# A change to a kernel

A Trainium2 kernel in raw Bass. Each change is traced through the code before it is run; then its result is given, and at the end why.

## The inputs

From the reference program:

~~~python
kernel_name = 'mk_vit_tower_d1_tok_img512_r4_b1c55b'
~~~

The reference program's inputs, by name, type and shape:

~~~text
x: float32 [64, 3, 224, 224]
L0_tok_W: float32 [128, 2352]
L0_tok_b: float32 [128]
L0_tok_class_token: float32 [1, 128]
L0_tok_pos_embed: float32 [65, 128]
L0_attn_Wx: float32 [512, 128]
L0_attn_bx: float32 [512]
L0_attn_Wfx: float32 [512, 128]
L0_attn_bfx: float32 [512]
L0_attn_Wslice: float32 [32, 64]
L0_attn_bslice: float32 [32]
L0_attn_Wq: float32 [64, 64]
L0_attn_Wk: float32 [64, 64]
L0_attn_Wv: float32 [64, 64]
L0_attn_Wout: float32 [128, 512]
L0_attn_bout: float32 [128]
L0_attn_temperature: float32 [1, 8, 1, 1]
L0_ffn_Wq: float32 [128, 128]
L0_ffn_bq: float32 [128]
L0_ffn_Wk: float32 [128, 128]
L0_ffn_bk: float32 [128]
L0_ffn_Wv: float32 [128, 128]
L0_ffn_bv: float32 [128]
L0_ffn_Wo: float32 [128, 128]
L0_ffn_bo: float32 [128]
L0_ffn_g1: float32 [128]
L0_ffn_beta1: float32 [128]
L0_ffn_g2: float32 [128]
L0_ffn_beta2: float32 [128]
L0_ffn_Wg: float32 [128, 8]
L0_ffn_bg: float32 [8]
L0_ffn_W1: float32 [8, 128, 512]
L0_ffn_b1: float32 [8, 512]
L0_ffn_W2: float32 [8, 512, 128]
L0_ffn_b2: float32 [8, 128]
~~~

## The kernel

This version passes the check below. Parts that the changes do not touch are left out, as marked.

~~~python
import concourse.bass as bass
from concourse import mybir
from contextlib import ExitStack
def vit_tower_kernel(nc, x, tok_w, tok_b, tok_cls, tok_pos,
                     wx, bx, wfx, bfx, wslice, bslice, wq, wk, wv, wout, bout, temp,
                     f_wq, f_bq, f_wk, f_bk, f_wv, f_bv, f_wo, f_bo, g1, beta1, g2, beta2,
                     wg, bg, w1, b1, w2, b2, out):
    fp32 = mybir.dt.float32
    int32 = mybir.dt.int32
    uint32 = mybir.dt.uint32
    ALU = mybir.AluOpType
    ACT = mybir.ActivationFunctionType
    AX = mybir.AxisListType.X
    B, C, IMG, _ = x.shape
    D = tok_w.shape[0]
    S = tok_pos.shape[0]
    NP = 8
    PS = IMG // NP
    NPP = NP * NP
    GI = 4
    G = B // GI
    R = GI * S
    H, M = temp.shape[1], wslice.shape[0]
    DH = wslice.shape[1]
    HH = H // 4
    Q = GI * HH
    DH2 = D // H
    E, _, HID = w1.shape
    HC = HID // D
    TAIL = PS // (C + 1)
    STEPS = PS - TAIL
    assert C == 3 and STEPS == C * TAIL and 4 * M == 128 and D == 128
    T128 = 128
    NT = (B * S) // T128 + E
    EPS = 1e-5
    UNITS = 2 * GI
    UH = H // 2
    UW = UH * S
    VW = DH2 + 1
    T_SLOT = [2, 2, 2, 3, 3, 3, 3, 3]
    T_FIRST = [0, 1, 1, 2, 2, 2, 1, 3]
# ... lines 42 to 44 left out
    LAST = G + 7
    RW = D + 4
    REG = -(-(B * S) // T128) * T128 + T128
    NONE = E * REG
    BLANK = 2 * E * T128
    ctx = ExitStack()
    with ctx:
        def sb(name, shape, dt=fp32):
            return ctx.enter_context(nc.sbuf_tensor(name, shape, dt))
        def ps(name, cols=512):
            return ctx.enter_context(nc.psum_tensor(name, [128, cols], fp32))
        def sem(name):
            return ctx.enter_context(nc.semaphore(name))
        xs_dram = nc.dram_tensor("rows_by_expert", (E * REG + E * T128, RW), fp32, kind="Internal").ap()
        blank_dram = nc.dram_tensor("blank_rows", (E * T128, RW), fp32, kind="Internal").ap()
        h_dram = nc.dram_tensor("h_rows", (B * S + BLANK, D), fp32, kind="Internal").ap()
        XCOLS = GI * NP * IMG
# ... lines 62 to 71 left out
        hT_all = sb("hT_all", [D, G, R])
        ident = sb("ident", [128, 128])
# ... lines 74 to 80 left out
        w_log = sb("w_log", [D, H * M])
        w_stp = sb("w_stp", [D, H, 2 * DH])
        woutT = sb("woutT", [128, 4, D])
        bout_col = sb("bout_col", [D, 1])
        wq_aug = sb("wq_aug", [D, D])
        wk_aug = sb("wk_aug", [D, D])
        wv_aug = sb("wv_aug", [D, D])
# ... lines 88 to 145 left out
        ps_a2 = ps("ps_a2", 1024)
        ps_a3 = ps("ps_a3")
        ps_f = ps("ps_f")
        ps_s = ps("ps_s")
        ps_e = ps("ps_e")
        s_ld = [sem(f"weights_loaded{k}") for k in range(8)]
# ... lines 152 to 154 left out
        s_dve0 = sem("setup_dve")
        s_pool0 = sem("setup_pool")
        s_pe0 = sem("setup_pe")
# ... lines 158 to 165 left out
        s_hT = sem("tokens_transposed")
        s_hTc = sem("tokens_transposed_kept")
# ... lines 168 to 251 left out
        NTH = -(-(B * S) // T128)
        NR = 4
# ... lines 254 to 261 left out
        NJ = NT // 4 + 1
# ... lines 263 to 305 left out
        s_out = sem("out_stored")
        def tile_bodies(eng, body, last=NT):
            for k in range(8):
                body(k, k // 4, k % 4)
            with eng.Fori(2, last // 4, 1) as j:
                for q in range(4):
                    body(j * 4 + q, j, q)
            for k in range(last // 4 * 4, NT + 4):
                body(k, k // 4, k % 4)
        def tile(k, lag):
            return 0 <= k - lag < NT if isinstance(k, int) else True
        def entry(t, k):
            return t[0:1, k:k + 1] if isinstance(k, int) else t[0:1, bass.ds(k, 1)]
        PACK = 4
        def tile_experts(eng, table, lag):
            held = {}
            def expert(k, j, q):
                if q == 0:
                    held[0] = eng.value_load(entry(table, j), min_val=0, max_val=E ** PACK - 1)
                if not tile(k, lag):
                    return None
                return (held[0] // E ** q) % E
            return expert
        block = ctx.enter_context(nc.Block())
        def upto(eng, s, per, g, k=None):
            n = g * per + (per if k is None else k)
            if isinstance(g, int) and n <= 0:
                return
            eng.wait_ge(s, n)
        def bodies(eng, body, end=G, start=0):
            for i in range(start, LOOP0):
                body(i, i // 2, i % 2)
            with eng.Fori(LOOP0 // 2, end // 2, 1) as j:
                for p in range(2):
                    body(j * 2 + p, j, p)
            for i in range(end, LAST):
                body(i, i // 2, i % 2)
        def part(t, g, n):
            return t[:, g * n:(g + 1) * n] if isinstance(g, int) else t[:, bass.ds(g * n, n)]
        def on(i, lag):
            return 0 <= i - lag < G if isinstance(i, int) else True
        DVE0 = {}
        n = 0
        for name in ("pad_zero", "wpad", "aug1", "aug2", "aug3", "wx1", "wx2", "wfx1", "wfx2", "wslT", "idA",
                     "pos", "cls", "itemp", "wlog", "wstp", "wout", "wvo", "negk", "wqa", "wqs", "wka", "wva"):
            n += 1
            DVE0[name] = n
        PE0 = {name: k + 1 for k, name in enumerate(("wslT", "A", "pos", "wlog", "wstp", "wout", "wvo"))}
        TB = (STEPS + 3) // 4
        wtok_nat = xbuf[1][:, 0:C * PS * PS]
        assert C * PS * PS == tok_w.shape[1]
        wpad = xbuf[1][:, C * PS * PS:C * PS * PS + STEPS * 128]
        hT_cols = hT_all[:, :, :].rearrange("p g r -> p (g r)")
        blank = [hT_cols[:, c0:c0 + E * RW].rearrange("p (e n) -> p e n", e=E) for c0 in (7 * R, 7 * R + E * RW)]
        wx_nat = x_all[0:DH, 3 * H:4 * H, :]
        wfx_nat = x_all[0:DH, 0:H, :]
        wout_nat = hT_all[:, 0:2, 0:256].rearrange("p a n -> p a n")
        wq_nat = x_all[0:DH, H, 0:DH]
        wk_nat = x_all[0:DH, H, DH:2 * DH]
        wv2 = kT[:, 0, 0:2 * DH]
        wout_raw = km[:, :, :, :].rearrange("p a h n -> p (a h n)")[:, 0:4 * D]
        wsl_nat = x_all[0:M, H + 2, 0:DH]
        wslT = x_all[0:DH, H + 3, 0:M]
# ... lines 369 to 375 left out
        itemp = hT_all[:, 3, H:2 * H]
        cls_col = hT_all[:, 3, 2 * H:2 * H + 1]
        neg_keep = hT_all[:, 3, 2 * H + 1:2 * H + 2]
        lastq = hT_all[:, 4, 0:D]
        lastk = hT_all[:, 5, 0:D]
        lastv = hT_all[:, 6, 0:D]
        natq = hT_all[:, 4, D:2 * D]
        natk = hT_all[:, 5, D:2 * D]
        natv = hT_all[:, 6, D:2 * D]
        def row(a, n=128):
            return a.rearrange("(o n) -> o n", o=1).broadcast_to([n, a.shape[0]])
        def image_of(p, b):
            return xbuf[p][:, b * NP * IMG:(b + 1) * NP * IMG]
        def load_pixels(eng, g, p, zeroed=None):
            if not isinstance(g, int) or g >= 2:
                upto(eng, s_tok, 1, g - 2)
            for b in range(GI):
                if zeroed is not None:
                    eng.wait_ge(*zeroed[b])
                for c in range(C):
                    src = x[bass.ds(g * GI + b, 1), c, :, :].rearrange("o h w -> (o h) w") if not isinstance(g, int) \
                        else x[g * GI + b, c, :, :]
                    dst = image_of(p, b)[32 * c:32 * c + PS, :].rearrange("p (a w) -> p a w", a=NP)
                    eng.dma_start(dst, src.rearrange("(a y) w -> y a w", y=PS)).then_inc(s_x[p], 16)
        def blank_rows(eng, experts):
            eng.wait_ge(s_padi, 1)
            for e in experts:
                first = eng.value_load(entry(pad_i, e), min_val=0, max_val=NONE)
                eng.dma_start(xs_dram[bass.ds(first, T128), :], blank_dram[e * T128:(e + 1) * T128, :]).then_inc(s_pads, 16)
        def sp_tail(sp):
# ... lines 406 to 410 left out
            def load(k, j, q):
                first = sp.value_load(entry(tr_i, k), min_val=0, max_val=NONE + (E - 1) * T128)
                upto(sp, s_xtP, 1, k - NR)
                upto(sp, s_xb, 1, k - NR)
                sp.dma_start(xt[:, q, :], xs_dram[bass.ds(first, T128), :]).then_inc(s_xt[q], 16)
            for k in range(3):
                load(k, 0, k)
            def body(k, j, q):
                if not isinstance(k, int) or k + 3 < NT:
                    load(k + 3, j, (q + 3) % NR)
# ... lines 421 to 425 left out
        def pool_pause(n):
            upto(nc.gpsimd, s_pause, 1, n - 1)
            nc.gpsimd.tensor_tensor(pool_pause_out[:, :], ones[0:1, 0:1], ones[0:1, 0:1], ALU.add).then_inc(s_pause, 1)
        def pool_tail(pool):
            for p in range(2):
                pool.wait_ge(s_hst[p], 16 * (G // 2))
            pool.wait_ge(s_pads, 16 * (E + 4))
            def body(k, j, q):
                if tile(k, 4):
                    upto(pool, s_z, 1, k - 4)
                    upto(pool, s_ix, 1, k - 4)
                    pool_pause(G + k - 4)
                    pool.indirect_dma_start(h_dram, bass.IndirectOffsetOnAxis(ap=idx[:, q:q + 1], axis=0),
                                            zb[:, q, :], None, compute_op=ALU.add).then_inc(s_zadd[q], 16)
                if tile(k, 3):
                    t, a = k - 3, (q + 1) % 2
                    upto(pool, s_mc, 3, t)
                    nc.gpsimd.tensor_tensor(rs_m[:, a:a + 1], ve_m[:, a:a + 1], mhalf[:, 0:1], ALU.pow).then_inc(s_mr, 1)
            tile_bodies(pool, body)
        def pe_tail(pe):
            pe.wait_ge(s_moew, 64)
            upto(pe, s_base, 1, G - 1)
            nc.tensor.transpose(ps_a1[:, 0:E * HC], b1_nat, ident[0:E * HC, 0:E * HC]).then_inc(s_b1p, 1)
            pe.wait_ge(s_pk, 1)
            expert = tile_experts(pe, pk_w2, 2)
            ps_x = (ps_s, ps_e)
            ps_y = (ps_a3, ps_f)
            def body(k, j, q):
                a, o_ = q % 2, (q + 1) % 2
                ed = expert(k, j, q)
                if tile(k, 1):
                    upto(pe, s_xtT, 1, k - 1)
                    upto(pe, s_w1c, 1, k - 1)
                    upto(pe, s_gl, 1, k - 3)
                    for c in range(HC):
                        c0 = o_ * HID + c * 128
                        mm = nc.tensor.matmul(ps_a2[:, c0:c0 + 128], w1c[:, o_, c * 128:(c + 1) * 128], xtT[:, o_, :],
                                              start=True, stop=True)
                    mm.then_inc(s_w1, 1)
                if tile(k, 0):
                    pe.wait_ge(s_xt[q], (j + 1) * 16)
                    upto(pe, s_xtT, 1, k - 2)
                    nc.tensor.transpose(ps_x[a][:, 0:D], xt[:, q, 0:D], ident[:, :]).then_inc(s_xtP, 1)
                if tile(k, 2):
                    upto(pe, s_gl, 1, k - 2)
                    upto(pe, s_rz, 1, k - 4)
                    for c in range(HC):
                        mm = nc.tensor.matmul(ps_y[a][:, 0:D], hbT[:, a, c, :],
                                              w2_sb[:, bass.ds(ed, 1), c, :].rearrange("p o n -> p (o n)"),
                                              start=(c == 0), stop=(c == HC - 1))
                    mm.then_inc(s_w2, 1)
            tile_bodies(pe, body)
        def act_tail(act):
            blank_rows(act, range(4, E))
            act.preload_act_table(ACT.Gelu)
            ps_x = (ps_s, ps_e)
            def body(k, j, q):
                a, o_ = q % 2, (q + 1) % 2
                if tile(k, 0):
                    upto(act, s_xtP, 1, k)
                    upto(act, s_w1, 1, k - 2)
                    nc.scalar.activation(xtT[:, a, :], ps_x[a][:, 0:D], ACT.Copy).then_inc(s_xtT, 1)
                if tile(k, 1):
                    upto(act, s_w1, 1, k - 1)
                    upto(act, s_w2, 1, k - 3)
                    for c in range(HC):
                        c0 = o_ * HID + c * 128
                        g = nc.scalar.activation(hbT[:, o_, c, :], ps_a2[:, c0:c0 + 128], ACT.Gelu,
                                                 bias=w1c[:, o_, HID + c:HID + c + 1])
                    g.then_inc(s_gl, 1)
            tile_bodies(act, body)
        RC = {name: k + 1 for k, name in enumerate((
            "pad", "cnt", "cmp", "nt", "ntc", "step", "le", "te", "lew", "row", "row2", "tef", "pk1", "pk1s", "pk2", "pk2s", "pki"))}
        def dve_tail(dve):
            v = nc.vector
            done = [0]
            def step(ins, name):
                done[0] += 1
                assert RC[name] == done[0], name
                ins.then_inc(s_rc, 1)
                dve.wait_ge(s_rc, done[0])
# ... lines 507 to 514 left out
            step(v.tensor_scalar(step_e[:, :], nt[:, :], -float(T128), float(REG), ALU.mult, ALU.add), "step")
# ... lines 516 to 535 left out
            ps_y = (ps_a3, ps_f)
            def body(k, j, q):
                a, o_ = q % 2, (q + 1) % 2
                ea = expert(k, j, q)
                z = tile(k, 4)
                if tile(k, 0):
                    upto(dve, s_w1, 1, k - 2)
                    upto(dve, s_gl, 1, k - 2)
                    upto(dve, s_w1c, 1, k - 1)
                    v.memset(pause[:, 1:2], 0.0)
                    v.tensor_copy(w1c[:, a, :], w1_sb[:, bass.ds(ea, 1), :].rearrange("p o n -> p (o n)")).then_inc(s_w1c, 1)
                if tile(k, 3):
                    t, d = k - 3, (q + 1) % NR
                    if not isinstance(k, int) or t >= NR:
                        dve.wait_ge(s_zadd[d], 16 * (t // NR if isinstance(k, int) else (j if q == 3 else j - 1)))
                    upto(dve, s_w2, 1, t)
                    upto(dve, s_xb, 1, t)
                    v.tensor_tensor(zb[:, d, :], xb[:, d, :], ps_y[o_][:, 0:D], ALU.add).then_inc(s_rz, 1)
                    v.tensor_copy(idx[:, d:d + 1], idf[:, d:d + 1]).then_inc(s_ix, 1)
                if tile(k, 0):
                    dve.wait_ge(s_xt[q], (j + 1) * 16)
                    v.tensor_copy(idf[:, q:q + 1], xt[:, q, D:D + 1])
                    v.tensor_tensor(xb[:, q, :], xt[:, q, 0:D], b2_bc[:, bass.ds(ea, 1), :].rearrange("p o n -> p (o n)"),
                                    ALU.add).then_inc(s_xb, 1)
                if tile(k, 3):
                    upto(dve, s_rz, 1, t)
                    v.bn_stats(st_m[:, :], zb[:, d, :]).then_inc(s_mc, 1)
                if z:
                    v.scalar_tensor_tensor(zb[:, q, :], zb[:, q, :], mv_m[:, a, 0:1], g2_bc[:, :], ALU.subtract, ALU.mult)\
                        .then_inc(s_mn, 1)
                if tile(k, 3):
                    upto(dve, s_mc, 3, t, 1)
                    v.memset(pause[:, 0:1], 0.0)
                    v.bn_aggr(mv_m[:, o_, :], st_m[:, :]).then_inc(s_mc, 1)
                if z:
                    upto(dve, s_mr, 1, k - 4)
                    upto(dve, s_mn, 1, k - 4)
                    v.scalar_tensor_tensor(zb[:, q, :], zb[:, q, :], rs_m[:, a:a + 1], beta2_bc[:, :], ALU.mult, ALU.add)\
                        .then_inc(s_z, 1)
                if tile(k, 3):
                    upto(dve, s_mc, 3, t, 2)
                    v.tensor_scalar(ve_m[:, o_:o_ + 1], mv_m[:, o_, 1:2], EPS, None, ALU.add).then_inc(s_mc, 1)
            tile_bodies(dve, body)
        @block.sync
        def _(sp):
            sp.dma_start(wtok_nat, tok_w).then_inc(s_ld[0], 16)
            sp.dma_start(pos_nat, tok_pos).then_inc(s_ld[1], 16)
            sp.dma_start(cls_col, tok_cls.rearrange("o n -> n o")).then_inc(s_ld[1], 16)
            sp.dma_start(b_tok[:, :], tok_b.rearrange("(n o) -> n o", o=1)).then_inc(s_ld[1], 16)
            load_pixels(sp, 0, 0, ((s_xzd, 1), (s_xzd, 2), (s_xz, 1), (s_xz, 2)))
            for nat, last, wd, bd_ in ((natq, lastq, f_wq, f_bq), (natk, lastk, f_wk, f_bk), (natv, lastv, f_wv, f_bv)):
                sp.dma_start(nat[0:D - 1, :], wd[0:D - 1, :]).then_inc(s_ld[5], 16)
                sp.dma_start(nat[D - 1:D, :], row(bd_, 1)).then_inc(s_ld[5], 16)
                sp.dma_start(last, wd[D - 1:D, :].broadcast_to([D, D])).then_inc(s_ld[5], 16)
            sp.dma_start(wo_sb[:, :], f_wo).then_inc(s_ld[6], 16)
            sp.dma_start(wg_sb[:, :], wg).then_inc(s_ld[6], 16)
            sp.dma_start(bo_bc[:, :], row(f_bo, S)).then_inc(s_ld[7], 16)
            sp.dma_start(g1_bc[:, :], row(g1, S)).then_inc(s_ld[7], 16)
            sp.dma_start(beta1_bc[:, :], row(beta1, S)).then_inc(s_ld[7], 16)
            sp.dma_start(bg_bc[:, :], row(bg, S)).then_inc(s_ld[7], 16)
            sp.dma_start(g2_bc[:, :], row(g2)).then_inc(s_ld[7], 16)
            sp.dma_start(beta2_bc[:, :], row(beta2)).then_inc(s_ld[7], 16)
            sp.wait_ge(s_padt, 5)
            for k, dst in enumerate((blank_dram, xs_dram[NONE:NONE + E * T128, :])):
                first = B * S + k * E * T128
                sp.dma_start(dst.rearrange("(e p) n -> p e n", p=T128), blank[k]).then_inc(s_pads, 16)
                sp.dma_start(h_dram[first:first + E * T128, :].rearrange("(e p) n -> p e n", p=T128), blank[k][:, :, 0:D])\
                  .then_inc(s_pads, 16)
            load_pixels(sp, 1, 1, tuple((s_xz, 3 + b) for b in range(GI)))
            def body(i, j, p):
                if on(i, 0) and (not isinstance(i, int) or i + 2 < G):
                    load_pixels(sp, i + 2, p)
                if on(i, 3):
                    g = i - 3
                    upto(sp, s_h2, 1, g)
                    dst = h_dram[bass.ds(g * R, R), :] if not isinstance(g, int) else h_dram[g * R:(g + 1) * R, :]
                    sp.dma_start(dst.rearrange("(b s) d -> s b d", s=S), h2[:, 1 - p, :, :]).then_inc(s_hst[1 - p], 16)
            bodies(sp, body, G - 2)
            upto(sp, s_tok, 1, G - 1)
            sp.dma_start(w1_sb[:, :, 0:HID], w1.rearrange("e c n -> c e n")).then_inc(s_moew, 16)
            sp.dma_start(w2_sb, w2.rearrange("e (c p) n -> p e c n", p=D)).then_inc(s_moew, 16)
            sp.dma_start(b1_nat, b1.rearrange("e (c n) -> (e c) n", c=HC)).then_inc(s_moew, 16)
            sp.dma_start(b2_bc, b2.rearrange("(o e) n -> o e n", o=1).broadcast_to([128, E, D])).then_inc(s_moew, 16)
            sp_tail(sp)
        @block.gpsimd
        def _(pool):
            nc.gpsimd.memset(ident[:, :], 0.0).then_inc(s_pool0, 1)
            pool.wait_ge(s_pool0, 1)
            nc.gpsimd.affine_select(out=ident[:, :], in_=ident[:, :], compare_op=ALU.not_equal, fill=1.0,
# ... lines 625 to 668 left out
            def rstd(name, s_chain, s_r, g):
                _, _, ve, rs = lnb[name]
                upto(pool, s_chain, 3, g)
                nc.gpsimd.tensor_tensor(rs[0:S, :], ve[0:S, :], mhalf[0:S, :], ALU.pow).then_inc(s_r, 1)
            def masked_k(g, u, p):
                b, hf = u // 2, u % 2
                upto(pool, s_s2p, UNITS, g, u - 1)
                kv = kT[:, p, b * S:(b + 1) * S].unsqueeze(1).broadcast_to([D, UH, S])
                mv = head_mask[:, hf * UH:(hf + 1) * UH].unsqueeze(2).broadcast_to([D, UH, S])
                nc.gpsimd.tensor_tensor(km[:, u % 2, :, :], kv, mv, ALU.mult).then_inc(s_km, 1)
            def body(i, j, p):
                g1, f1, f2, f3, f4 = i - 1, i - 4, i - 5, i - 6, i - 7
                A1, F1, F2, F3, F4 = (on(i, k) for k in (1, 4, 5, 6, 7))
                def masks(*units):
                    if F2:
                        for u in units:
                            masked_k(f2, u, 1 - p)
                if F2:
                    upto(pool, s_k, 1, f2)
                masks(0, 1)
                if F1:
                    rstd("f1", s_f1c, s_f1r, f1)
                if F3:
                    upto(pool, s_x2, 1, f3)
                    upto(pool, s_t, 1, f3 - 1)
                    nc.gpsimd.tensor_tensor(xr[:, :, :], part(x_all, f3, GI), bo_bc[:, :].unsqueeze(1).broadcast_to([S, GI, D]),
                                            ALU.add).then_inc(s_xr, 1)
                masks(2, 3)
                if A1:
                    rstd("a1", s_a1c, s_a1r, g1)
                masks(4)
                if F3:
                    rstd("f3", s_f3c, s_f3r, f3)
                masks(5)
                if F3:
                    upto(pool, s_tn, 1, f3)
                    nc.gpsimd.tensor_tensor(xr[:, :, :], xr[:, :, :], g1_bc[:, :].unsqueeze(1).broadcast_to([S, GI, D]),
                                            ALU.mult).then_inc(s_tg, 1)
                    upto(pool, s_tg, 1, f3)
                    upto(pool, s_tTp, 1, f3 - 2)
                    if not isinstance(f3, int) or f3 >= 2:
                        pool.wait_ge(s_scat[p], 16 * GI * ((f3 - 2) // 2 + 1 if isinstance(f3, int) else j - 3))
                    nc.gpsimd.tensor_tensor(ts[:, p, :, 0:D], xr[:, :, :], beta1_bc[:, :].unsqueeze(1).broadcast_to([S, GI, D]),
                                            ALU.add).then_inc(s_t, 1)
                masks(6, 7)
                if A1:
                    weights(g1, 0)
                if F4:
                    upto(pool, s_t, 1, f4)
                    upto(pool, s_id, 1, f4)
                    upto(pool, s_pos, 1, f4)
                    pool_pause(f4)
                    for b in range(GI):
                        pool.indirect_dma_start(xs_dram, bass.IndirectOffsetOnAxis(ap=pos_i[:, 1 - p, b:b + 1], axis=0),
                                                ts[:, 1 - p, b, :], None).then_inc(s_scat[1 - p], 16)
                if A1:
                    weights(g1, 1)
            def weights(g1, r):
                wv_ = w[:, 2 * r:2 * r + 2, :].rearrange("p b (h m) -> p (b h) m", m=M)
                upto(pool, s_wc, 2, g1, r + 1)
                nc.gpsimd.tensor_tensor(wv_, wv_, mx1[:, 2 * r * H:(2 * r + 2) * H].unsqueeze(2).broadcast_to([S, 2 * H, M]),
                                        ALU.mult).then_inc(s_w, 1)
            bodies(pool, body)
            pool_tail(pool)
        @block.tensor
        def _(pe):
            pe.wait_ge(s_pool0, 8)
            pe.wait_ge(s_dve0, DVE0["wpad"])
            wp = wpad.rearrange("p (s n) -> p s n", s=STEPS)
            for k in range(TB):
                if k >= 2:
                    pe.wait_ge(s_wt, k - 1)
                for q in range(4 * k, min(4 * k + 4, STEPS)):
                    last = nc.tensor.transpose(ps_a2[:, (q % 8) * 128:(q % 8) * 128 + 128], wp[:, q, :], ident[:, :])
                last.then_inc(s_pe0, 1)
            pe.wait_ge(s_ld[3], 64)
            nc.tensor.transpose(ps_a1[0:DH, 0:M], wsl_nat, ident[0:M, 0:M]).then_inc(s_pe0, 1)
            nc.tensor.matmul(ps_a1[0:DH, 128:128 + DH], wq_nat, wk_nat, start=True, stop=True).then_inc(s_pe0, 1)
            pe.wait_ge(s_ld[1], 48)
            nc.tensor.transpose(ps_a1[:, 192:192 + S], pos_nat, ident[0:S, 0:S]).then_inc(s_pe0, 1)
            def patch_products(i, p, slot, half):
                g = i
# ... lines 751 to 762 left out
            def scores(g, u, pq):
                b = u // 2
                upto(pe, s_km, UNITS, g, u + 1)
                if u == 0:
                    upto(pe, s_q, 1, g)
                upto(pe, s_s2, UNITS, g, u)
                nc.tensor.matmul(ps_s[0:S, 0:UW], qT[:, pq, b * S:(b + 1) * S],
                                 km[:, u % 2, :, :].rearrange("p h s -> p (h s)"), start=True, stop=True)\
                    .then_inc(s_s2p, 1)
            def exp_transposes(g, u):
                upto(pe, s_e2, UNITS, g, u + 1)
                upto(pe, s_eT, UNITS, g, u)
                upto(pe, s_cx, UNITS, g, u)
                for h in range(UH):
                    mm = nc.tensor.transpose(ps_e[0:S, h * S:(h + 1) * S], e2[:, u % 2, h * S:(h + 1) * S], ident[0:S, 0:S])
                mm.then_inc(s_eTp, 1)
            def contexts(g, u, pq):
                b, hf = u // 2, u % 2
                upto(pe, s_eT, UNITS, g, u + 1)
                if u == 0:
                    upto(pe, s_v2, 1, g)
                c0 = 300 + (u % 2) * UH * VW
                for h in range(UH):
                    hd = hf * UH + h
                    mm = nc.tensor.matmul(ps_e[0:S, c0 + h * VW:c0 + (h + 1) * VW], eT[:, u % 2, h * S:(h + 1) * S],
                                          va[:, pq, b, hd * VW:(hd + 1) * VW], start=True, stop=True)
                mm.then_inc(s_cp, 1)
            def token_outputs(g, jc, pw):
                hh, jj = jc // 2, jc % 2
                if jc == 0:
                    upto(pe, s_osb, 2, g)
                    upto(pe, s_wT, 1, g)
                    upto(pe, s_h2, 1, g - 1)
                upto(pe, s_ox, 4, g, jc)
                for b in range(GI):
                    mm = nc.tensor.matmul(ps_a3[:, b * S:(b + 1) * S], osb[:, b * HH + hh, jj * 128:(jj + 1) * 128],
                                          wT[:, pw, b * HH + hh, :], start=True, stop=True)
                mm.then_inc(s_oxp, 1)
            def body(i, j, p):
                g1, g2, g3, f1, f2, f3, f4 = (i - k for k in range(1, 8))
                T, A1, A2, A3, F1, F2, F3, F4 = (on(i, k) for k in range(8))
                for slot in range(8):
# ... lines 805 to 822 left out
                    if slot == 4:
# ... lines 824 to 829 left out
                        if F1:
                            upto(pe, s_q, 1, f1)
                            nc.tensor.matmul(ps_f[:, 0:R], wk_aug[:, :], xaT[:, :], start=True, stop=True).then_inc(s_kp, 1)
                    if T:
                        patch_products(i, p, slot, 0)
# ... lines 835 to 881 left out
                    if slot == 3:
# ... lines 883 to 894 left out
                        if F1:
                            upto(pe, s_xaT, 1, f1)
                            upto(pe, s_r3, 1, f3)
                            nc.tensor.matmul(ps_f[:, 0:R], wq_aug[:, :], xaT[:, :], start=True, stop=True).then_inc(s_qp, 1)
                    if slot == 4:
                        if A1:
# ... lines 901 to 975 left out
                    if T and 0 < slot < 6:
                        patch_products(i, p, slot, 1)
            pe.wait_ge(s_wt, TB)
            body(0, 0, 0)
            pe.wait_ge(s_dve0, DVE0["wslT"])
            nc.tensor.matmul(ps_f[:, 0:H * M], e_last, bsl_row.rearrange("p a n -> p (a n)"), start=True, stop=False)
            for h in range(H):
                last = nc.tensor.matmul(ps_f[:, h * M:(h + 1) * M], wx_nat[:, h, :], wslT, start=False, stop=(h == H - 1))
            last.then_inc(s_pe0, 1)
            pe.wait_ge(s_dve0, DVE0["idA"])
            for h in range(H):
                last = nc.tensor.matmul(ps_a2[:, h * 128:(h + 1) * 128], wfx_nat[:, h, :], idA, start=True, stop=True)
            last.then_inc(s_pe0, 1)
            pe.wait_ge(s_ld[4], 48)
            wo4 = wout_nat.rearrange("p a (c n) -> p a c n", c=2)
            for k in range(4):
                last = nc.tensor.transpose(ps_a3[:, k * 128:(k + 1) * 128], wo4[:, k // 2, k % 2, :], ident[:, :])
            last.then_inc(s_pe0, 1)
            pe.wait_ge(s_dve0, DVE0["wout"])
            pe.wait_ge(s_ldv, 32)
            nc.tensor.matmul(ps_a3[:, :], wv2, wout_raw, start=True, stop=True).then_inc(s_pe0, 1)
            pe.wait_ge(s_dve0, DVE0["wva"])
            pe.wait_ge(s_ld[6], 32)
            bodies(pe, body, start=1)
            pe_tail(pe)
        @block.scalar
        def _(act):
            act.dma_start(wx_nat, wx.rearrange("(h d) c -> d h c", d=DH)).then_inc(s_ld[2], 16)
            act.dma_start(wfx_nat, wfx.rearrange("(h d) c -> d h c", d=DH)).then_inc(s_ld[2], 16)
            act.dma_start(bx_nat, bx.rearrange("(h d) -> d h", d=DH), allow_slow_non_contiguous=True).then_inc(s_ld[2], 16)
            act.dma_start(bfx_nat, bfx.rearrange("(h d) -> d h", d=DH), allow_slow_non_contiguous=True).then_inc(s_ld[2], 16)
            act.dma_start(wq_nat, wq).then_inc(s_ld[3], 16)
            act.dma_start(wk_nat, wk).then_inc(s_ld[3], 16)
            act.dma_start(wsl_nat, wslice).then_inc(s_ld[3], 16)
            act.wait_ge(s_wv2, 1)
            for k in range(2):
                act.dma_start(wv2[k * DH:(k + 1) * DH, k * DH:(k + 1) * DH], wv).then_inc(s_ldv, 16)
            act.dma_start(bsl_row.rearrange("p a (h m) -> p (a h) m", m=M),
                         bslice.rearrange("(o n) -> o n", o=1).unsqueeze(1).broadcast_to([1, H, M]))\
              .then_inc(s_ld[3], 16)
            act.dma_start(wout_nat, wout.rearrange("p (a n) -> p a n", a=2)).then_inc(s_ld[4], 16)
            act.dma_start(bout_col[:, :], bout.rearrange("(n o) -> n o", o=1)).then_inc(s_ld[4], 16)
            act.dma_start(temp_bc, row(temp.rearrange("a h b c -> (a h b c)"))).then_inc(s_ld[4], 16)
            act.preload_act_table(ACT.Exp)
            def pixel_tail(n, p, c):
                if c == 0:
                    act.wait_ge(s_x[p], n * 16 * C * GI)
                px = xbuf[p].rearrange("p (a n) -> p a n", n=PS)
                copy(px[96:96 + PS, :, c * TAIL:(c + 1) * TAIL], px[32 * c:32 * c + PS, :, STEPS:PS], s_tail)
            def copy(dst, src, s):
                nc.scalar.activation(dst, src, ACT.Copy).then_inc(s, 1)
            pixel_tail(1, 0, 0)
            def body(i, j, p):
                g1, g2, g3, f1, f2, f3 = (i - k for k in range(1, 7))
                T, A1, A2, A3, F1, F2, F3 = (on(i, k) for k in range(7))
                if isinstance(i, int) and i == 7:
                    act.wait_ge(s_pads, 64)
                for slot in range(8):
                    gc_, uc, C_ = (f3, 7, F3) if slot == 0 else (f2, slot - 1, F2)
                    if C_:
                        upto(act, s_eTp, UNITS, gc_, uc + 1)
                        upto(act, s_cp, UNITS, gc_, uc - 1)
                        copy(eT[:, uc % 2, :], ps_e[0:S, 0:UW], s_eT)
                    if F2:
                        upto(act, s_s2, UNITS, f2, slot + 1)
                        nc.scalar.activation(e2[:, slot % 2, :], e2[:, slot % 2, :], ACT.Exp).then_inc(s_e2, 1)
                    if slot == 0:
                        if A1:
                            upto(act, s_hT, 1, g1)
                            copy(part(hT_all, g1, 1), hT[:, :, :].rearrange("p b s -> p (b s)").unsqueeze(1), s_hTc)
                        if A2:
                            upto(act, s_wTp, 1, g2)
                            upto(act, s_oxp, 4, g2 - 2)
                            copy(wT[:, p, :, :].rearrange("p (a q) s -> p a (q s)", a=2),
# ... lines 1050 to 1081 left out
                    if slot == 4:
# ... lines 1083 to 1086 left out
                        if A3:
                            upto(act, s_oTp, 1, g3)
                            upto(act, s_hp2, 1, g3 - 1)
                            nc.scalar.activation(oT[:, :], ps_a3[:, 0:R], ACT.Identity, bias=bout_col[:, :]).then_inc(s_oT, 1)
                        if A1:
                            upto(act, s_sub1, 2, g1, 1)
# ... lines 1093 to 1115 left out
                    if slot == 6:
                        if A3:
                            upto(act, s_hp2, 1, g3)
                            upto(act, s_x2, 1, g3 - 2)
                            if not isinstance(g3, int) or g3 >= 2:
                                act.wait_ge(s_hst[1 - p], 16 * ((g3 - 2) // 2 + 1 if isinstance(g3, int) else j - 2 + p))
                            copy(h2[:, 1 - p, :, :], ps_a3[0:S, :].rearrange("p (b n) -> p b n", b=GI), s_h2)
                        if F3:
# ... lines 1124 to 1146 left out
        def _(dve):
            v = nc.vector
            n0 = [0]
            def step(ins, name=None):
                n0[0] += 1
                if name is not None:
                    assert DVE0[name] == n0[0], (name, n0[0])
                ins.then_inc(s_dve0, 1)
                dve.wait_ge(s_dve0, n0[0])
            wp = wpad.rearrange("p (s n) -> p s n", s=STEPS)
            step(v.memset(wpad.rearrange("p (s c n) -> p s c n", s=STEPS, c=4)[:, :, :, PS:32], 0.0), "pad_zero")
# ... lines 1158 to 1167 left out
            for k in range(TB):
                dve.wait_ge(s_pe0, k + 1)
                n = min(4, STEPS - 4 * k) * 128
                v.tensor_copy(wt4[:, 512 * k:512 * k + n], ps_a2[:, (k % 2) * 512:(k % 2) * 512 + n]).then_inc(s_wt, 1)
            step(v.memset(xn[:, :, D - 1:D], 1.0), "aug1")
            step(v.memset(xa[:, :, D - 1:D], 1.0), "aug2")
            step(v.memset(va[:, :, :, :].rearrange("p a b n -> p (a b n)"), 1.0), "aug3")
            dve.wait_ge(s_ld[2], 64)
            for nat, bias, n1, n2 in ((wx_nat, bx_nat, "wx1", "wx2"), (wfx_nat, bfx_nat, "wfx1", "wfx2")):
                step(v.tensor_tensor(nat[:, :, 0:D - 1], nat[:, :, 0:D - 1],
                                     nat[:, :, D - 1:D].broadcast_to([DH, H, D - 1]), ALU.subtract), n1)
                step(v.tensor_copy(nat[:, :, D - 1:D], bias.unsqueeze(2)), n2)
            dve.wait_ge(s_pool0, 8)
            v.memset(e_last[:, 0:D - 1], 0.0)
            v.memset(e_last[:, D - 1:D], 1.0)
            dve.wait_ge(s_pe0, TB + PE0["pos"])
            v.tensor_copy(idA[:, 0:DH], ident[0:DH, 0:DH])
            step(v.tensor_copy(wslT, ps_a1[0:DH, 0:M]), "wslT")
            step(v.tensor_scalar(idA[:, DH:2 * DH], ps_a1[0:DH, 128:128 + DH], float(DH) ** -0.5, None, ALU.mult), "idA")
            step(v.tensor_copy(posT[:, :], ps_a1[:, 192:192 + S]), "pos")
            dve.wait_ge(s_ld[1], 48)
            step(v.tensor_scalar(hT[:, :, 0:1], posT[:, 0:1].unsqueeze(1).broadcast_to([D, GI, 1]), cls_col, None, ALU.mult), "cls")
            dve.wait_ge(s_ld[4], 48)
            step(v.reciprocal(itemp, temp_bc), "itemp")
            dve.wait_ge(s_pe0, TB + PE0["wlog"])
            step(v.tensor_tensor(w_log[:, :].rearrange("p (h m) -> p h m", h=H),
                                 ps_f[:, 0:H * M].rearrange("p (h m) -> p h m", h=H),
                                 itemp.unsqueeze(2).broadcast_to([D, H, M]), ALU.mult), "wlog")
            dve.wait_ge(s_pe0, TB + PE0["wstp"])
            step(v.tensor_copy(w_stp[:, :, :].rearrange("p h n -> p (h n)"), ps_a2[:, :]), "wstp")
            dve.wait_ge(s_pe0, TB + PE0["wout"])
            step(v.tensor_copy(wout_raw, ps_a3[:, :]), "wout")
            dve.wait_ge(s_pe0, TB + PE0["wvo"])
            step(v.tensor_copy(woutT[:, :, :].rearrange("p h n -> p (h n)"), ps_a3[:, :]), "wvo")
            dve.wait_ge(s_ld[5], 9 * 16)
            step(v.tensor_scalar(neg_keep, ident[:, D - 1:D], -1.0, None, ALU.add), "negk")
            step(v.scalar_tensor_tensor(wq_aug[:, :], lastq, neg_keep, natq, ALU.mult, ALU.add), "wqa")
            step(v.tensor_scalar(wq_aug[:, :], wq_aug[:, :], float(DH2) ** -0.5, None, ALU.mult), "wqs")
            step(v.scalar_tensor_tensor(wk_aug[:, :], lastk, neg_keep, natk, ALU.mult, ALU.add), "wka")
            step(v.scalar_tensor_tensor(wv_aug[:, :], lastv, neg_keep, natv, ALU.mult, ALU.add), "wva")
            dve.wait_ge(s_gapz, 2)
            v.memset(zeros[:, :], 0.0)
            dve.wait_ge(s_ld[7], 96)
            dve.wait_ge(s_iota, 13)
            def norm_sums(name, src, s_chain, g):
                st = lnb[name][0]
                for b in range(GI):
                    ins = v.bn_stats(st[0:S, b, :], src[:, b, :])
                ins.then_inc(s_chain, 1)
            def norm_moments(name, s_chain, g):
                st, mv, ve, _ = lnb[name]
                upto(dve, s_chain, 3, g, 1)
                v.memset(pause[0:S, 0:1], 0.0)
                for b in range(GI):
                    ins = v.bn_aggr(mv[0:S, b, :], st[0:S, b, :])
                ins.then_inc(s_chain, 1)
                upto(dve, s_chain, 3, g, 2)
                v.tensor_scalar(ve[0:S, :].unsqueeze(2), mv[0:S, :, 1:2], EPS, None, ALU.add).then_inc(s_chain, 1)
            def norm_stats(name, src, s_chain, g):
                norm_sums(name, src, s_chain, g)
                norm_moments(name, s_chain, g)
            def norm_apply(name, dst, src, cols, s_r, s_done, g):
                _, mv, _, rs = lnb[name]
                upto(dve, s_r, 1, g)
                for b in range(GI):
                    ins = v.tensor_scalar(dst(b), src[:, b, 0:cols], mv[0:S, b, 0:1], rs[0:S, b:b + 1],
                                          ALU.subtract, ALU.mult)
                ins.then_inc(s_done, 1)
            def body(i, j, p):
                g1, g2, g3, f1, f2, f3, f4 = (i - k for k in range(1, 8))
                T, A1, A2, A3, F1, F2, F3, F4 = (on(i, k) for k in range(8))
                psh = ps_a1[0:S, :].rearrange("p (b n) -> p b n", b=GI)
                for slot in range(8):
# ... lines 1241 to 1255 left out
                    if slot == 7:
                        if T:
# ... lines 1258 to 1260 left out
                            v.scalar_tensor_tensor(hT[:, :, 1:S], ps_t[:, 0:GI * NPP].rearrange("p (b n) -> p b n", b=GI),
                                                   b_tok[:, :], posT[:, 1:S].unsqueeze(1).broadcast_to([D, GI, NPP]),
                                                   ALU.add, ALU.mult).then_inc(s_hT, 1)
                        if on(i, 3):
                            upto(dve, s_h2, 1, g3)
                            norm_sums("f1", h2[:, 1 - p, :, :], s_f1c, g3)
                    if slot == 0:
# ... lines 1268 to 1273 left out
                        if F4:
# ... lines 1275 to 1280 left out
                            v.tensor_tensor(eqb[:, :, :], eqb[:, :, :], wsc[:, :].unsqueeze(1).broadcast_to([S, GI, E]),
                                            ALU.mult).then_inc(s_oc, 1)
                            upto(dve, s_oc, 4, f4, 3)
                            v.tensor_reduce(rmx[:, 1, :], eqb[:, :, :], AX, ALU.max).then_inc(s_oc, 1)
# ... lines 1285 to 1288 left out
                    if slot == 1:
                        if A2:
                            gp = ps_a2[:, :].rearrange("p (q n) -> p q n", q=Q)
                            upto(dve, s_gp, 1, g2)
                            v.tensor_scalar(rn[:, :].unsqueeze(2), gp[:, :, D - 1:D], EPS, None, ALU.add).then_inc(s_gc, 1)
                            upto(dve, s_gc, 2, g2, 1)
                            v.reciprocal(rn[:, :], rn[:, :]).then_inc(s_gc, 1)
                            upto(dve, s_gc, 2, g2)
                            upto(dve, s_vp, 1, g2 - 1)
                            v.tensor_tensor(gn[:, :, :], gp, rn[:, :].unsqueeze(2).broadcast_to([128, Q, 128]),
                                            ALU.mult).then_inc(s_gn, 1)
                    if slot == 3:
                        if F3:
# ... lines 1302 to 1309 left out
                    if slot == 4:
                        if F4:
# ... lines 1312 to 1317 left out
                            v.tensor_tensor(base[:, :], base[:, :], ps_s[0:S, c1:c1 + E], ALU.add).then_inc(s_base, 1)
                            v.tensor_tensor(rkb[:, :, :], rkb[:, :, :], ohb[:, :, :], ALU.mult).then_inc(s_rkc, 1)
                            upto(dve, s_rkc, 3, f4, 2)
                            v.tensor_reduce(pos_f[:, :], rkb[:, :, :], AX, ALU.add).then_inc(s_rkc, 1)
# ... lines 1322 to 1325 left out
                    if slot == 5:
# ... lines 1327 to 1335 left out
                        if F3:
                            if not isinstance(f3, int) or f3 >= 2:
                                dve.wait_ge(s_scat[p], 16 * GI * ((f3 - 2) // 2 + 1 if isinstance(f3, int) else j - 3))
                            tid = ts[:, p, :, D:D + 1]
                            v.tensor_scalar(tid, tid, float(2 * R), None, ALU.add).then_inc(s_id, 1)
                    if slot == 6 and A2:
                        upto(dve, s_aexp, 1, g2)
# ... lines 1343 to 1346 left out
                        v.tensor_tensor(sc[:, :, :], sc[:, :, :], smx[:, :].unsqueeze(2).broadcast_to([128, Q, M]),
                                        ALU.mult).then_inc(s_ac, 1)
                        upto(dve, s_ac, 4, g2)
                        upto(dve, s_osp, 1, g2 - 1)
# ... lines 1351 to 1353 left out
                    if C_:
                        c0 = 300 + (uc % 2) * UH * VW
                        cv = ps_e[0:S, c0:c0 + UH * VW].rearrange("p (h n) -> p h n", h=UH)
                        upto(dve, s_cp, UNITS, gc_, uc + 1)
                        v.reciprocal(rcx[:, uc % 2, :].unsqueeze(2), cv[:, :, DH2:VW]).then_inc(s_cr, 1)
                        upto(dve, s_cr, UNITS, gc_, uc + 1)
                        if uc == 0:
# ... lines 1361 to 1382 left out
                            upto(dve, s_gtp, 1, f3)
                            v.tensor_tensor(glb[:, :, :], ps_f[0:S, 0:GI * E].rearrange("p (b n) -> p b n", b=GI),
                                            bg_bc[:, :].unsqueeze(1).broadcast_to([S, GI, E]), ALU.add).then_inc(s_gt, 1)
            def weight_sums(g1, r):
                m = mx1[:, 2 * r * H:(2 * r + 2) * H]
                upto(dve, s_exp1, 2, g1, r + 1)
                v.tensor_reduce(m, w[:, 2 * r:2 * r + 2, :].rearrange("p b (h m) -> p (b h) m", m=M), AX, ALU.add).then_inc(s_ws, 1)
                upto(dve, s_ws, 2, g1, r + 1)
                v.reciprocal(m, m).then_inc(s_wc, 1)
            def self_max(dve, v, g1, r):
                lv = ps_a1[0:S, :].rearrange("p (a m) -> p a m", m=M)
                upto(dve, s_lg, 2, g1, r + 1)
                v.tensor_reduce(mx1[:, 2 * r * H:(2 * r + 2) * H], lv, AX, ALU.max).then_inc(s_mx1, 1)
                upto(dve, s_mx1, 2, g1, r + 1)
                upto(dve, s_gp, 1, g1 - 1)
                v.tensor_tensor(w[:, 2 * r:2 * r + 2, :].rearrange("p b (h m) -> p (b h) m", m=M), lv,
                                mx1[:, 2 * r * H:(2 * r + 2) * H].unsqueeze(2).broadcast_to([S, 2 * H, M]), ALU.subtract)\
                    .then_inc(s_sub1, 1)
            bodies(dve, body)
            dve_tail(dve)
_INS = ['x', 'L0_tok_W', 'L0_tok_b', 'L0_tok_class_token', 'L0_tok_pos_embed',
        'L0_attn_Wx', 'L0_attn_bx', 'L0_attn_Wfx', 'L0_attn_bfx', 'L0_attn_Wslice', 'L0_attn_bslice',
        'L0_attn_Wq', 'L0_attn_Wk', 'L0_attn_Wv', 'L0_attn_Wout', 'L0_attn_bout', 'L0_attn_temperature',
        'L0_ffn_Wq', 'L0_ffn_bq', 'L0_ffn_Wk', 'L0_ffn_bk', 'L0_ffn_Wv', 'L0_ffn_bv', 'L0_ffn_Wo', 'L0_ffn_bo',
        'L0_ffn_g1', 'L0_ffn_beta1', 'L0_ffn_g2', 'L0_ffn_beta2', 'L0_ffn_Wg', 'L0_ffn_bg',
        'L0_ffn_W1', 'L0_ffn_b1', 'L0_ffn_W2', 'L0_ffn_b2']
_OUTS = [((64, 65, 128), 'float32')]
def kernel(**inputs):
    import numpy as _np
    import concourse.bacc as _bacc
    from concourse import mybir as _mybir
    from concourse.bass_utils import run_bass_kernel_spmd as _run
    nc = _bacc.Bacc("TRN2", target_bir_lowering=False, num_devices=1)
    arrays, args = {}, []
    for name in _INS:
        a = _np.ascontiguousarray(inputs[name])
        arrays[f"in_{name}"] = a
        args.append(nc.dram_tensor(f"in_{name}", a.shape, _mybir.dt.from_np(a.dtype), kind="ExternalInput").ap())
    for i, (shape, dtype) in enumerate(_OUTS):
        dt = _mybir.dt.from_np(_np.dtype(dtype))
        args.append(nc.dram_tensor(f"out_{i}", shape, dt, kind="ExternalOutput").ap())
# ... lines 1424 to 1427 left out
~~~

## The check

Each version is built for the chip and then run in the instruction-level simulator with its race detector on. The run must end, and the outputs must be finite and agree with the reference within bounds. A version can fail by a data race, a semaphore race, a deadlock, NaN or inf, wrong values, a read of memory that it has not written, or a refusal by the build. The simulator fills memory that was never written with NaN and refuses most reads of bytes that still belong to an earlier tile. The race detector takes semaphore waits and drains, with what follows from them, as order. Queue order serves between TensorE's matmuls and transposes, except in the row-tile case below; on another engine it does not order a compute instruction's write after an earlier compute instruction's read, whatever the distance. It also counts as data races, when nothing orders them, two engines on one PSUM bank and 32-partition quadrant, reads included; two matmuls from different row tiles of one tiling mode into one bank and quadrant; and two Pool instructions in which different Q7 cores both read or both write the same 16 partitions, the cores being counted from each operand's start partition. A wait on an engine's compute instruction covers its earlier compute instructions. Most reads of SBUF or PSUM bytes last written under another tensor's name are refused, padding included.

## Change 1, to the kernel above

~~~diff
--- before.py
+++ after.py
@@ -347,7 +347,7 @@
         DVE0 = {}
         n = 0
         for name in ("pad_zero", "wpad", "aug1", "aug2", "aug3", "wx1", "wx2", "wfx1", "wfx2", "wslT", "idA",
-                     "pos", "cls", "itemp", "wlog", "wstp", "wout", "wvo", "negk", "wqa", "wqs", "wka", "wva"):
+                     "pos", "cls", "itemp", "wlog", "wstp", "wout", "negk", "wqa", "wqs", "wka", "wva", "wvo"):
             n += 1
             DVE0[name] = n
         PE0 = {name: k + 1 for k, name in enumerate(("wslT", "A", "pos", "wlog", "wstp", "wout", "wvo"))}
@@ -991,12 +991,15 @@
             for k in range(4):
                 last = nc.tensor.transpose(ps_a3[:, k * 128:(k + 1) * 128], wo4[:, k // 2, k % 2, :], ident[:, :])
             last.then_inc(s_pe0, 1)
-            pe.wait_ge(s_dve0, DVE0["wout"])
+            pe.wait_ge(s_dve0, DVE0["wlog"])
+            body(1, 0, 1)
+            pe.wait_ge(s_dve0, DVE0["wva"])
             pe.wait_ge(s_ldv, 32)
             nc.tensor.matmul(ps_a3[:, :], wv2, wout_raw, start=True, stop=True).then_inc(s_pe0, 1)
-            pe.wait_ge(s_dve0, DVE0["wva"])
+            body(2, 1, 0)
+            pe.wait_ge(s_dve0, DVE0["wvo"])
             pe.wait_ge(s_ld[6], 32)
-            bodies(pe, body, start=1)
+            bodies(pe, body, start=3)
             pe_tail(pe)
         @block.scalar
         def _(act):
@@ -1189,22 +1192,6 @@
             step(v.tensor_scalar(hT[:, :, 0:1], posT[:, 0:1].unsqueeze(1).broadcast_to([D, GI, 1]), cls_col, None, ALU.mult), "cls")
             dve.wait_ge(s_ld[4], 48)
             step(v.reciprocal(itemp, temp_bc), "itemp")
-            dve.wait_ge(s_pe0, TB + PE0["wlog"])
-            step(v.tensor_tensor(w_log[:, :].rearrange("p (h m) -> p h m", h=H),
-                                 ps_f[:, 0:H * M].rearrange("p (h m) -> p h m", h=H),
-                                 itemp.unsqueeze(2).broadcast_to([D, H, M]), ALU.mult), "wlog")
-            dve.wait_ge(s_pe0, TB + PE0["wstp"])
-            step(v.tensor_copy(w_stp[:, :, :].rearrange("p h n -> p (h n)"), ps_a2[:, :]), "wstp")
-            dve.wait_ge(s_pe0, TB + PE0["wout"])
-            step(v.tensor_copy(wout_raw, ps_a3[:, :]), "wout")
-            dve.wait_ge(s_pe0, TB + PE0["wvo"])
-            step(v.tensor_copy(woutT[:, :, :].rearrange("p h n -> p (h n)"), ps_a3[:, :]), "wvo")
-            dve.wait_ge(s_ld[5], 9 * 16)
-            step(v.tensor_scalar(neg_keep, ident[:, D - 1:D], -1.0, None, ALU.add), "negk")
-            step(v.scalar_tensor_tensor(wq_aug[:, :], lastq, neg_keep, natq, ALU.mult, ALU.add), "wqa")
-            step(v.tensor_scalar(wq_aug[:, :], wq_aug[:, :], float(DH2) ** -0.5, None, ALU.mult), "wqs")
-            step(v.scalar_tensor_tensor(wk_aug[:, :], lastk, neg_keep, natk, ALU.mult, ALU.add), "wka")
-            step(v.scalar_tensor_tensor(wv_aug[:, :], lastv, neg_keep, natv, ALU.mult, ALU.add), "wva")
             dve.wait_ge(s_gapz, 2)
             v.memset(zeros[:, :], 0.0)
             dve.wait_ge(s_ld[7], 96)
@@ -1398,7 +1385,25 @@
                 v.tensor_tensor(w[:, 2 * r:2 * r + 2, :].rearrange("p b (h m) -> p (b h) m", m=M), lv,
                                 mx1[:, 2 * r * H:(2 * r + 2) * H].unsqueeze(2).broadcast_to([S, 2 * H, M]), ALU.subtract)\
                     .then_inc(s_sub1, 1)
-            bodies(dve, body)
+            body(0, 0, 0)
+            dve.wait_ge(s_pe0, TB + PE0["wlog"])
+            step(v.tensor_tensor(w_log[:, :].rearrange("p (h m) -> p h m", h=H),
+                                 ps_f[:, 0:H * M].rearrange("p (h m) -> p h m", h=H),
+                                 itemp.unsqueeze(2).broadcast_to([D, H, M]), ALU.mult), "wlog")
+            dve.wait_ge(s_pe0, TB + PE0["wstp"])
+            step(v.tensor_copy(w_stp[:, :, :].rearrange("p h n -> p (h n)"), ps_a2[:, :]), "wstp")
+            dve.wait_ge(s_pe0, TB + PE0["wout"])
+            step(v.tensor_copy(wout_raw, ps_a3[:, :]), "wout")
+            dve.wait_ge(s_ld[5], 9 * 16)
+            step(v.tensor_scalar(neg_keep, ident[:, D - 1:D], -1.0, None, ALU.add), "negk")
+            step(v.scalar_tensor_tensor(wq_aug[:, :], lastq, neg_keep, natq, ALU.mult, ALU.add), "wqa")
+            step(v.tensor_scalar(wq_aug[:, :], wq_aug[:, :], float(DH2) ** -0.5, None, ALU.mult), "wqs")
+            step(v.scalar_tensor_tensor(wk_aug[:, :], lastk, neg_keep, natk, ALU.mult, ALU.add), "wka")
+            step(v.scalar_tensor_tensor(wv_aug[:, :], lastv, neg_keep, natv, ALU.mult, ALU.add), "wva")
+            body(1, 0, 1)
+            dve.wait_ge(s_pe0, TB + PE0["wvo"])
+            step(v.tensor_copy(woutT[:, :, :].rearrange("p h n -> p (h n)"), ps_a3[:, :]), "wvo")
+            bodies(dve, body, start=2)
             dve_tail(dve)
 _INS = ['x', 'L0_tok_W', 'L0_tok_b', 'L0_tok_class_token', 'L0_tok_pos_embed',
         'L0_attn_Wx', 'L0_attn_bx', 'L0_attn_Wfx', 'L0_attn_bfx', 'L0_attn_Wslice', 'L0_attn_bslice',
~~~

### Trace

1. The diff, in order.
- The `DVE0` name list: `wvo` moves from position 18 to the end. New values: `wlog` 15, `wstp` 16, `wout` 17, `negk` 18, `wqa` 19, `wqs` 20, `wka` 21, `wva` 22, `wvo` 23.
- PE: after the `wout_nat` transposes it waits for `wlog` and runs `body(1, 0, 1)`. Then it waits for `wva`, issues the `wvo` matmul into `ps_a3`, runs `body(2, 1, 0)`, waits for `wvo`, and runs `bodies(..., start=3)`.
- DVE: the steps from `wlog` to `wva` leave the place before the first body.
- DVE: they reappear after `body(0, 0, 0)`. `body(1, 0, 1)` follows, then the `wvo` copy, then `bodies(start=2)`.
- ACT, SP and Pool are unchanged.

2. Do the counts agree? DVE issues `wlog`, `wstp`, `wout`, `negk`, `wqa`, `wqs`, `wka`, `wva`, then `wvo`. The assertion in `step` compares `DVE0[name] == n0[0]`, and 15 to 23 match this order. `PE0` is untouched: `wlog` 4, `wstp` 5, `wout` 6, `wvo` 7, and PE issues them in that order. Each threshold is reached by one producer, so the count is sound.

3. Is there a cycle? PE `body(0)` already ran before the setup products, and DVE `body(0)` needs only its patch results. DVE then waits for `TB + 4`, `TB + 5` and `TB + 6`. PE issues all three after `body(0)` and before it waits for 15, with only earlier DVE steps and `s_ld[4]` in front. DVE reaches 22 without PE `body(1)`. DVE `body(1)` runs beside PE `body(1)`. PE then finds 22 met, issues increment `TB + 7`, and DVE copies `woutT`. No cycle shows in the printed lines.

4. Which setup data lives in buffers that the bodies overwrite? Among the printed aliases:
- `wout_nat = hT_all[:, 0:2, 0:256]`
- `itemp = hT_all[:, 3, H:2 * H]`, with `neg_keep` also in group 3
- `natq`, `lastq` and their partners in groups 4 to 6
- `wv2` in `kT`, and `wout_raw` in `km`

`hT_all` has shape `[D, G, R]`, with R = 4 * 65 = 260. The four transposes therefore read columns 0 to 255 of group 0 and of group 1.

5. Who writes `hT_all`? ACT does, in slot 0 under `A1`: `upto(act, s_hT, 1, g1)` and `copy(part(hT_all, g1, 1), ...)`. At i = 1, g1 = 0, so the wait is `s_hT >= 1` and the write covers `hT_all[:, 0, 0:260]`. At i = 2 it is group 1. This overlaps `wout_nat` exactly.

6. What ordered that write before the change? `s_hT` is raised by the DVE `scalar_tensor_tensor` in slot 7 of body i. DVE `body(0)` stood behind `dve.wait_ge(s_pe0, TB + PE0["wout"])`. So `s_hT = 1` implied that the four PE transposes had completed, and the ACT copy was covered.

7. What orders it now? DVE `body(0, 0, 0)` comes before every one of those waits. The last printed `s_pe0` wait in front of it is `TB + PE0["pos"]`, value `TB + 3`. The `s_hT` increment needs the patch products of PE `body(0)`. On PE these precede the chain `wlog` matmuls, `wstp` matmuls, `pe.wait_ge(s_ld[4], 48)`, transposes of `wo4`. Hence `s_hT = 1` implies nothing about the transposes.

8. Does ACT have another wait that closes it? It issues the `wout_nat` DMA itself but never waits for `s_ld[4]` in the printed code. Before slot 0 of body 1, its printed waits are `s_wv2` and, in `pixel_tail`, `s_x[p]`. Other waits of ACT `body(0)` are in left-out lines (1050 to 1146).
Pixel loads into `xbuf[1]` wait for `s_xz` from left-out Pool lines. They have cause to wait for the token weights kept in `xbuf[1]`, but `wout_nat` is not there. Nothing printed ties them to `TB + 6`.

9. Does the engine model give an order? PE and ACT are separate engines. The architecture overview of the Trainium skill says engines run in parallel and synchronize only through semaphores, so elapsed time supplies no order. The PE read of group 0 and the ACT write of group 0 are unordered. The group 1 copy is better covered: it needs `s_hT >= 2`, raised by DVE `body(1)`, which stands behind the `wout` wait.
The same missing link touches the DMA write of `wout_nat`. DVE's `dve.wait_ge(s_ld[4], 48)` still precedes `itemp` and `body(0)`, so that load has landed before `s_hT = 1`. Only the PE read is exposed.

10. The remaining aliases of step 4. `itemp` and `neg_keep` in group 3 are overwritten at i = 4, and groups 4 to 6 later; each needs `s_hT` from DVE bodies behind step 22. `kT` and `km` are filled at the F stages, from i = 4 on. By then PE has passed its `wvo` matmul, and later DVE results stand behind the `wvo` copy. These close.

11. PSUM. PE `body(1)` starts after 15, while DVE may still be reading `ps_a2` for `wstp` and `ps_a3` for `wout`. Whether its early slots write those banks is in left-out lines. `ps_f` is covered by the `wlog` wait. In `body(2)` the `wvo` copy of `ps_a3` on DVE runs beside PE work whose banks are partly left out, and so is the place of the first `woutT` read. No verdict is drawn from either.

12. Weighing. Counts and the wait graph hold. The fault that rests on printed lines is the ACT copy into `hT_all[:, 0, :]`, released by `s_hT >= 1`, against the PE transposes of `wout_nat` in the same bytes. The moved DVE wait for `TB + PE0["wout"]` used to join them. The detector judges by order, so it should report this on any schedule unless an unprinted ACT wait covers it. Wrong output weights would only be a consequence, so a data race is the forecast.

Verdict before the run: it fails with a data race (chance of passing: 10 in 100).

### Result

The version failed with a data race.

~~~text
RaceCondition: Single-core race (core 0)
WRITE(hT_all) without proper synchronization with prior op READ(hT_all) which is PE instruction #63, but this WRITE is only synchronized with PE instructions through #45.
Prior Instruction I-1674 :  PE Matmult wait:S[weights_loaded4]>=48 out=[dt.float32@ps_a3_set:[[512, 128], [1, 128]]] in=[dt.float32@ident_set:[[128, 128], [1, 128]], dt.float32@hT_all_set:[[4160, 128], [1, 128]]] start_tensor_calc=True stop_tensor_calc=True is_transpose=True tile_size=(128, 128) tile_position=(0, 0) 
Current Instruction I-5539 : ACT Activation wait:S[tokens_transposed]>=1 out=[dt.float32@hT_all_set:[[4160, 128], [1, 260]]] in=[dt.float32@hT_set:[[260, 128], [1, 260]], 0, 1, 0] func=ActivationFunctionType.Copy  update:S[tokens_transposed_kept]++1
~~~

## Trying a fix

Step 7 found this fault: the ACT copy I-5539, released by tokens_transposed>=1, overwrites `hT_all` group 0, while ACT knows PE only through #45 and transpose I-1674 is #63. ACT must wait for `TB + PE0["wout"]` before its first copy; this keeps DVE `body(0, 0, 0)` early.

~~~diff
--- before.py
+++ after.py
@@ -1046,4 +1046,6 @@
                         if A1:
                             upto(act, s_hT, 1, g1)
+                            if isinstance(i, int) and i == 1:
+                                act.wait_ge(s_pe0, TB + PE0["wout"])
                             copy(part(hT_all, g1, 1), hT[:, :, :].rearrange("p b s -> p (b s)").unsqueeze(1), s_hTc)
                         if A2:
~~~

The increment to `TB + 6` sits on the last of the four transposes, so the wait covers both groups of `wout_nat`, and ACT keeps that order at i = 2. PE reaches it after `body(0, 0, 0)`, needing only earlier DVE steps and loads that ACT has issued, so no cycle appears. The later `wvo` increment follows in PE order. The remaining risk is a second race on `ps_a2`, `ps_a3` or a scratch alias in left-out lines. Chance of passing: 82 in 100.

The patched version passed the check.

The run confirms that one wait closes the race and that no second fault shows in the simulator; the patched version was not run on a chip. It cures the fault, giving up the overlap of the first `hT_all` copy, and the ACT work behind it, with the transposes. The cause's "before its first copy" is false: `pixel_tail(1, 0, 0)` copies earlier, without this wait. The forecast's doubt about left-out lines did not come true.

## Why change 1 failed

The deciding rule is the check's, and the Trainium skill's architecture overview agrees: engines run in parallel and only semaphores order them. Before the change, DVE waited for `TB + PE0["wout"]` ahead of `bodies(dve, body)`, so `s_hT = 1` implied finished transposes. A chip is exposed too: an early copy would put tokens into the output weights. Whether timing ever permits that was not run.

The trace in hindsight. The forecast was right, for the right cause; steps 5 to 7 decided it. One slip: step 5 says "This overlaps `wout_nat` exactly"; each copy covers 260 columns and the view only 256 per group. The `DVE0` values 15 to 23 and `PE0` values 4 to 7 recount correctly. The result settles step 8's doubt: no unprinted ACT wait covers the transposes. Step 11 left the PSUM banks open because of left-out lines; the patched version keeps that order of PE and DVE work, and the checker found no race there.

To carry over. When a loop body is hoisted above setup steps, list every buffer that setup data borrows from the loop, and check that the waits ahead of each first overwrite, taken together, still imply the last setup read on every engine. The patch meets this with a second wait, although `s_hT = 1` alone still does not imply the transposes.
